# A change to a kernel

A Trainium2 kernel in Tile for eight cores. Each change is traced through the code before it is run; then its result is given, and at the end why.

## The inputs

From the reference program:

~~~python
kernel_name = 'mk_adj_ffn_d1_adj_r2_b35186'
~~~

The reference program's inputs, by name, type and shape, before any split over the cores:

~~~text
x: bfloat16 [10000, 128]
adj: bfloat16 [10000, 10000]
L0_gnn_item_feat: bfloat16 [10000, 128]
L0_gnn_W_item: bfloat16 [128, 128]
L0_gnn_b_item: bfloat16 [128]
L0_gnn_W_user: bfloat16 [128, 128]
L0_gnn_b_user: bfloat16 [128]
L0_ffn_Wg: bfloat16 [128, 8]
L0_ffn_bg: bfloat16 [8]
L0_ffn_bias: bfloat16 [8]
L0_ffn_W1: bfloat16 [8, 128, 256]
L0_ffn_b1: bfloat16 [8, 256]
L0_ffn_W2: bfloat16 [8, 256, 128]
L0_ffn_b2: bfloat16 [8, 128]
~~~

## The kernel

This version passes the check below.

~~~python
from contextlib import ExitStack
import concourse.tile as tile
from concourse import bass, mybir
from concourse.expressions import smax
from concourse.libnrt import CoreAddress, get_dma_mask_from_physical, logical_to_physical_core_id
BF = mybir.dt.bfloat16
F32 = mybir.dt.float32
U32 = mybir.dt.uint32
ACTF = mybir.ActivationFunctionType
ALU = mybir.AluOpType
POOL, SP = mybir.EngineType.Pool, mybir.EngineType.SP
R = 1264
PRE = 112
QW = 2496
Q3 = 8720
N = 10000
EPS = 1e-5
GROUPS = [[0], [1, 2], [3, 4], [5, 6], [7, 8], [9]]
LAST = len(GROUPS) - 1
FOLD = LAST + 1 - 1
ON_ACT = [8, 8, 8, 8, 0, 0]
CHAIN = [-1.0, 2.7, -0.4, 3.9, 7.7, 8.2]
EXPERT = [-0.2, 3.7, 0.4, 6.9, 8.8, 10.8]
MAIN = [0.0, 1.0, 2.0, 3.0, 4.0, 2.2, 7.4, 8.0, 6.9, 8.9]
GRAIN = 0.05
RELU_V = [1] * len(GROUPS)
SUM_P = [0] * len(GROUPS)
UNITS = [(0, 10), (10, 10), (20, 10), (30, 10)]
class Task:
    def __init__(self, name, engines, fn, deps=(), acq=None, rel=(), prio=0.0):
        self.name, self.engines, self.fn, self.deps = name, engines, fn, [d for d in deps if d is not None]
        self.acq, self.rel, self.prio = acq, rel, prio
        self.start = self.end = self.engine = None
HOP = {"DMA": 1.4}
TICK, SPARE = 3.4, 0.7
def list_schedule(tasks, slots, free):
    slots = {k: [0.0] * n for k, n in slots.items()}
    joint, users, left, ready = {}, {}, {}, []
    def arm(t):
        at = {e: 0.0 for e in t.engines}
        for d in t.deps:
            for e in at:
                at[e] = max(at[e], d.end + (0.0 if d.engine in ("PE", "DMA") and d.engine in at else HOP.get(d.engine, 0.2)))
        ready.append((t, at))
    for t in tasks:
        left[t] = len(t.deps)
        for d in t.deps:
            users.setdefault(d, []).append(t)
        if not t.deps:
            arm(t)
    order = []
    while ready:
        best = None
        for item in ready:
            t, at = item
            if t.acq:
                if not slots[t.acq]:
                    continue
                slot = min(slots[t.acq])
            else:
                slot = 0.0
            for e, dur in t.engines.items():
                st = max(at[e], slot, free.get(e, 0.0))
                key = (round((st + (dur if len(t.engines) > 1 else 0.0)) / GRAIN), t.prio, st)
                if best is None or key < best[0]:
                    best = (key, item, e, st, st + dur)
        assert best, [t.name for t, _ in ready][:10]
        _, item, e, st, end = best
        t = item[0]
        ready.remove(item)
        t.start, t.end, t.engine = st, end, e
        free[e] = end
        if t.acq:
            slots[t.acq].remove(min(slots[t.acq]))
        for pool, group, n in t.rel:
            done = joint.setdefault(group, [])
            done.append(end + 0.15)
            if len(done) == n:
                slots[pool].append(max(done))
        order.append(t)
        for u in users.get(t, ()):
            left[u] -= 1
            if not left[u]:
                arm(u)
    assert len(order) == len(tasks)
    order.sort(key=lambda t: t.start)
    return order
def idle(order, first):
    pe = [t for t in order if t.engine == "PE"]
    gaps = {None: pe[0].start - first}
    for a, b in zip(pe, pe[1:]):
        near = sum(max(0.0, min(t.end, a.end + TICK) - max(t.start, a.end - TICK)) for t in pe)
        if b.start - a.end > 0.25 and near < 2 * TICK * SPARE:
            gaps[a] = 0.6 * (b.start - a.end)
    return gaps
def input_shard_spec():
    return {}
def kernel(tc, ins, outs):
    import numpy as np
    nc = tc.nc
    adj, x, F = ins["adj"], ins["x"], ins["L0_gnn_item_feat"]
    out = outs[0]
    pid_a = nc.gpsimd.partition_id()
    rowA = nc.gpsimd.snap(pid_a * R, min_val=0, max_val=7 * R)
    rowPA = nc.gpsimd.snap(smax(pid_a * R - PRE, 0), min_val=0, max_val=7 * R - PRE)
    with ExitStack() as es:
        cpool = es.enter_context(tc.sbuf_pool(name="const", bufs=1))
        apool = es.enter_context(tc.sbuf_pool(name="adjp", bufs=6))
        tpool = es.enter_context(tc.sbuf_pool(name="tp", bufs=5))
        wpool = es.enter_context(tc.sbuf_pool(name="work", bufs=4))
        hpool = es.enter_context(tc.sbuf_pool(name="hid", bufs=4))
        ypool = es.enter_context(tc.sbuf_pool(name="ysum", bufs=2))
        ps_g = es.enter_context(tc.psum_pool(name="psg", bufs=2))
        ps_h = es.enter_context(tc.psum_pool(name="psh", bufs=2))
        ps_y = es.enter_context(tc.psum_pool(name="psy", bufs=2))
        ps_m = es.enter_context(tc.psum_pool(name="psm", bufs=2))
        es.enter_context(tc.manual_schedule())
        def C(shape, dt, name):
            return cpool.tile(shape, dt, name=name)
        table = np.zeros((128, 144), dtype=mybir.dt.np(BF))
        table[:, 0:128] = np.eye(128)
        table[:, 128:144] = np.tile(np.arange(8, dtype=np.float32), (128, 1)).view(mybir.dt.np(BF))
        tab_d = nc.inline_tensor(table, name="table_d")
        tab = C([128, 144], BF, "tab")
        ident, iota = tab[:, 0:128], tab[:, 128:144].bitcast(F32)
        xt = C([128, 10, 128], BF, "xt")
        edge = [C([128, 4, 640], BF, f"edge{q}") for q in range(4)]
        w2 = C([128, 2, 128], BF, "w2")
        ft = C([128, 40, 260], BF, "ft")
        bib = C([3, 128], BF, "bib")
        sT = C([3, 10, 128], BF, "sT")
        zer = C([128, 130], BF, "zer")
        brow = C([8, 256], BF, "brow")
        b2 = C([8, 128], BF, "b2")
        b1r = C([128, 2048], BF, "b1r")
        wg = C([128, 8], BF, "wg")
        gb2 = C([128, 2, 8], BF, "gb2")
        gb = C([128, 8], F32, "gb")
        W1 = C([128, 8, 256], BF, "W1")
        W2 = C([128, 8, 256], BF, "W2")
        mhalf = C([128, 10], F32, "mhalf")
        nc.gpsimd.memset(mhalf[:], -0.5)
        nc.vector.memset(ft[:, :, 0:2], 1.0)
        nc.vector.memset(ft[:, :, 258:260], 1.0)
        nc.vector.memset(ft[96:120, 20, :], 0.0)
        nc.vector.memset(sT[:], 1.0)
        nc.vector.memset(zer[:], 0.0)
        nc.vector.memset(b1r[:], 0.0)
        recv = [C([128, 7, len(g) * 128], BF, f"recv{i}") for i, g in enumerate(GROUPS[:-1])] + [C([PRE // 4, 7, 4, 128], BF, "recvl")]
        def urows(t):
            if t == 9:
                return (rowP, 1, 128)
            js = next(js for js in GROUPS if t in js)
            return (rowN + js[0] * 128 + t - js[0], len(js), 128)
        def load_f(q):
            b0, nb = UNITS[q]
            for a in range(4):
                n = 9 if (q == 3 and a < 3) else nb
                c0 = a * QW + b0 * 64 if (a < 3 or b0 < 20) else Q3 + (b0 - 20) * 64
                k = int(a == 3 and b0 == 20)
                nc.sync.dma_start(out=ft[32 * a:32 * a + 32, b0 + k:b0 + n, 2:258],
                                  in_=F[c0 + 64 * k:c0 + n * 64, :].rearrange("(b i t) d -> i b (t d)", i=32, t=2))
                if k:
                    nc.sync.dma_start(out=ft[120:128, b0, 2:258], in_=F[c0 + 48:c0 + 64, :].rearrange("(i t) d -> i (t d)", t=2))
        chunks = {}
        def load_part(t, q, w):
            at = apool.tile([128, 4, 1280], BF, name="at") if w == 2 else edge[q]
            r0, step, cnt = urows(t)
            for k in range(w):
                chunks[t, q + k] = at[:, :, 640 * k:640 * k + 640]
            for a in range(4):
                n = w * 640 - (64 if (q + w == 4 and a < 3) else 0)
                c0 = a * QW + q * 640 if (a < 3 or q < 2) else Q3 + (q - 2) * 640
                src = adj[bass.ds(r0, 128, step=step) if step > 1 else bass.ds(r0, 128), c0:c0 + n]
                nc.sync.dma_start(out=at[32 * a:32 * a + 32, :, 0:n], in_=src.rearrange("(u n) j -> u n j" if t == 9 else "(n u) j -> u n j", u=32),
                                  cond=(pid > 0) if t == 9 else None)
        load_f(0)
        pid = nc.sync.partition_id()
        rowN = nc.sync.snap(pid * R, min_val=0, max_val=7 * R)
        rowP = nc.sync.snap(smax(pid * R - PRE, 0), min_val=0, max_val=7 * R - PRE)
        nc.gpsimd.dma_start(out=tab[:], in_=tab_d[:, :])
        nc.gpsimd.dma_start(out=w2[:, 0, :], in_=ins["L0_gnn_W_item"][:, :])
        nc.gpsimd.dma_start(out=w2[:, 1, :], in_=ins["L0_gnn_W_user"][:, :])
        pos = 0
        while pos < 9:
            n = len(next(js for js in GROUPS if pos in js))
            m = n
            while pos + m < 9 and [pos + m + k for k in range(n)] in GROUPS:
                m += n
            src = x[bass.ds(rowA + pos * 128, 128 * m), :]
            if n == 1:
                nc.gpsimd.dma_start(out=xt[:, pos:pos + m, :], in_=src.rearrange("(g p) d -> p g d", p=128))
            else:
                nc.gpsimd.dma_start(out=xt[:, pos:pos + m, :].rearrange("p (g j) d -> p g (j d)", j=n), in_=src.rearrange("(g p j) d -> p g (j d)", p=128, j=n))
            pos += m
        nc.gpsimd.dma_start(out=xt[:, 9, :], in_=x[bass.ds(rowPA, 128), :].rearrange("(u n) d -> n u d", n=4))
        nc.gpsimd.dma_start(out=bib[0:2], in_=ins["L0_gnn_b_item"][None, :].broadcast_to([2, 128]))
        nc.gpsimd.dma_start(out=bib[2:3], in_=ins["L0_gnn_b_user"][None, :])
        nc.gpsimd.dma_start(out=wg[:], in_=ins["L0_ffn_Wg"][:, :])
        nc.gpsimd.dma_start(out=gb2[:, 0, :], in_=ins["L0_ffn_bg"][None, :].broadcast_to([128, 8]))
        nc.gpsimd.dma_start(out=gb2[:, 1, :], in_=ins["L0_ffn_bias"][None, :].broadcast_to([128, 8]))
        nc.gpsimd.dma_start(out=brow[:], in_=ins["L0_ffn_b1"][:, :])
        nc.gpsimd.dma_start(out=b2[:], in_=ins["L0_ffn_b2"][:, :])
        b1 = ins["L0_ffn_b1"][:, :]
        nc.gpsimd.dma_start(out=b1r[0:2, 0:2047], in_=bass.AP(b1.tensor, b1.offset, [[1, 2], [1, 2047]]))
        WT = C([128, 2, 128], BF, "WT")
        p = ps_m.tile([128, 2, 128], BF, name="m_ps")
        for i in range(2):
            nc.tensor.transpose(p[:, i, :], w2[:, i, :], ident)
        nc.scalar.copy(out=WT[:], in_=p[:])
        b1T = C([128, 2, 8], F32, "b1T")
        xnT = C([128, 10, 128], BF, "xnT")
        def norm_stats(src, js, tag):
            nt = len(js)
            st = wpool.tile([128, nt, 6], F32, name=f"st{tag}")
            mv = wpool.tile([128, nt, 2], F32, name=f"mv{tag}")
            for i, j in enumerate(js):
                nc.vector.bn_stats(out=st[:, i, :], in_=src(j))
            for i in range(nt):
                nc.vector.bn_aggr(out=mv[:, i, :], in_=st[:, i, :])
            ev = nc.vector if nt == 1 else nc.gpsimd
            ev.tensor_scalar(out=mv[:, :, 1:2], in0=mv[:, :, 1:2], scalar1=EPS, scalar2=None, op0=ALU.add)
            return mv
        def norm_rs(mv, nt, tag, power_only=False):
            rs = wpool.tile([128, nt, 2], F32, name=f"rs{tag}")
            nc.gpsimd.tensor_tensor(out=rs[:, :, 0:1], in0=mv[:, :, 1:2], in1=mhalf[:, 0:nt].unsqueeze(2), op=ALU.pow)
            if power_only:
                return rs
            nc.gpsimd.tensor_scalar(out=mv[:, :, 0:1], in0=mv[:, :, 0:1], scalar1=-1.0, scalar2=None, op0=ALU.mult)
            nc.gpsimd.tensor_tensor(out=rs[:, :, 1:2], in0=mv[:, :, 0:1], in1=rs[:, :, 0:1], op=ALU.mult)
            return rs
        def normalise(src, js, rs, tag):
            xn = wpool.tile([128, len(js), 128], BF, name=f"xn{tag}")
            for i, j in enumerate(js):
                nc.scalar.activation(out=xn[:, i, :], in_=src(j), func=ACTF.Identity, bias=rs[:, i, 1:2], scale=rs[:, i, 0:1])
            return xn
        tasks = []
        def task(name, engines, fn, deps=(), acq=None, rel=(), prio=0.0):
            t = Task(name, engines, fn, deps, acq, rel, prio)
            tasks.append(t)
            return t
        def mm(n):
            return (n / 1.95 + 2.5) / 1000
        cc = es.enter_context(tc.collective(replica_groups=[list(range(8))], shared_outs=[r[:] for r in recv], sems=len(GROUPS)))
        Ts = {}
        def transposes(t, q):
            at = chunks[t, q]
            T = tpool.tile([128, 10, 4, 64], BF, name="T")
            nb = 9 if q == 3 else 10
            nc.vector.transpose(T[:, 0:nb].rearrange("p b n u -> p n b u").bitcast(U32),
                                at[:, :, 0:nb * 64].rearrange("p n (b u) -> p n b u", u=64).bitcast(U32))
            if q == 3:
                nc.vector.transpose(T[96:128, 9].bitcast(U32), at[96:128, :, 576:640].bitcast(U32))
            Ts[t, q] = T
        Gs, summing = {}, [None]
        def open_sum(t):
            Gs[t] = ps_g.tile([128, 130], F32, name="G")
            nc.tensor.matmul(Gs[t][:], lhsT=zer[:, 0:128], rhs=zer[:], start=True, stop=False)
            summing[0] = t
        def keep_warm(us):
            t = summing[0]
            if t is None and "last" in Gs:
                for _ in range(int(us / 0.068)):
                    nc.tensor.matmul(Gs["last"][:], lhsT=zer[:, 0:128], rhs=zer[:], start=True, stop=True)
            elif t is not None:
                for _ in range(int(us / 0.068)):
                    nc.tensor.matmul(Gs[t][:], lhsT=zer[:, 0:128], rhs=zer[:], start=False, stop=False)
        def matmuls(t, q, half):
            T = Ts[t, q]
            if q == 0 and half == 0 and t not in Gs:
                open_sum(t)
            G = Gs[t]
            for b in range(5 * half, 5 * half + 5):
                p0 = 96 if (q == 3 and b == 9) else 0
                v = T[p0:128, b].rearrange("p n (u t) -> p (n u) t", t=2)
                last = q == 3 and b == 9
                nc.tensor.matmul(G[:, 0:129], lhsT=v[:, :, 0], rhs=ft[p0:128, 10 * q + b, 1:130], start=False, stop=False)
                nc.tensor.matmul(G[:, 1:130], lhsT=v[:, :, 1], rhs=ft[p0:128, 10 * q + b, 130:259], start=False, stop=last)
                if last:
                    summing[0] = None
        arrive, fload = {}, {}
        wload = None
        def load_w():
            nc.sync.dma_start(out=W1[:], in_=ins["L0_ffn_W1"][:, :, :].rearrange("e d h -> d e h"))
            nc.sync.dma_start(out=W2[:], in_=ins["L0_ffn_W2"][:, :, :].rearrange("e (p c) d -> p e (c d)", c=2))
        prev = None
        for t in range(10):
            w = 1 if t in (0, 9) else 2
            for q in range(0, 4, w):
                prev = task(f"load{t}.{q}", {"DMA": 1.98 * w + (0.0 if t else (0.9, 0.5, 0.0, 0.0)[q])}, lambda t=t, q=q, w=w: load_part(t, q, w), [prev], acq=f"edge{q}" if w == 1 else "at", prio=MAIN[t])
                for k in range(w):
                    arrive[t, q + k] = prev
                if t == 0 and q:
                    prev = fload[q] = task(f"F{q}", {"DMA": 1.98}, lambda q=q: load_f(q), [prev])
            if t == 1:
                prev = wload = task("W", {"DMA": 3.2}, load_w, [prev])
        small = {}
        at_ = None
        for n, dur in (("tab", 0.0), ("w2", 1.4), ("x0", 1.3), ("x2", 1.1), ("x8", 1.2), ("x9", 0.7), ("bi", 0.6), ("bu", 0.5), ("wg", 0.7), ("gb", 1.0), ("b1", 0.5), ("b2", 1.0), ("b1r", 0.5)):
            at_ = small[n] = task(n, {"SW": dur}, lambda: None, [at_])
        lnT = {}
        for js in ([0], [1, 2], [3, 4, 5, 6], [7, 8, 9]):
            d, n = {}, len(js)
            def st(js=js, d=d):
                d["mv"] = norm_stats(lambda j: xt[:, j, :], js, "a")
            def rs(js=js, d=d):
                d["rs"] = norm_rs(d["mv"], len(js), "a")
            def no(js=js, d=d):
                d["xn"] = normalise(lambda j: xt[:, j, :], js, d["rs"], "a")
            def tr(js=js, d=d):
                d["p"] = ps_m.tile([128, len(js), 128], BF, name="m_ps")
                for i in range(len(js)):
                    nc.tensor.transpose(d["p"][:, i, :], d["xn"][:, i, :], ident)
            def cp(js=js, d=d):
                nc.scalar.copy(out=xnT[:, js[0]:js[-1] + 1, :], in_=d["p"][:])
            a = task("ln", {"DVE": 0.36 + 0.235 * n}, st, [small["x0" if js[-1] < 2 else "x2" if js[-1] < 8 else "x9"]], prio=js[0])
            a = task("ln", {"POOL": 0.86 + 0.16 * n}, rs, [a], prio=js[0])
            a = task("ln", {"ACT": 0.39 * n}, no, [a], prio=js[0])
            a = task("ln", {"PE": mm(128) * n}, tr, [a], acq="m", prio=js[0])
            a = task("ln", {"ACT": 0.06 + 0.1 * n}, cp, [a], rel=[("m", ("ln", js[0]), 1)], prio=js[0])
            for j in js:
                lnT[j] = a
        bt = {}
        def b1a():
            bt["p"] = ps_m.tile([128, 2, 8], BF, name="m_ps")
            for k in range(2):
                nc.tensor.transpose(bt["p"][:, k, :], brow[:, k:256:2], ident[0:8, 0:8])
        def b1b():
            nc.scalar.copy(out=b1T[:], in_=bt["p"][:])
        b1t = task("b1", {"PE": 0.05}, b1a, [small["b1"]], acq="m")
        b1t = task("b1", {"ACT": 0.1}, b1b, [b1t], rel=[("m", "b1", 1)])
        gbt = task("gb", {"DVE": 0.07}, lambda: nc.vector.tensor_add(out=gb[:], in0=gb2[:, 0, :], in1=gb2[:, 1, :]), [small["gb"]])
        gsum, drained = {}, {}
        def drain(t):
            gt = gsum[t] = wpool.tile([128, 130], BF, name=f"gt{t % 2}")
            nc.scalar.copy(out=gt[:], in_=Gs[t][:])
        ptr = pmm = None
        for t in range(10):
            for q in range(4):
                w = 1 if t in (0, 9) else 2
                rel = [(f"edge{q}" if w == 1 else "at", ("at", t, q // w), w)]
                ptr = task(f"TR{t}.{q}", {"DVE": 1.40 if q < 3 else 1.47}, lambda t=t, q=q: transposes(t, q), [arrive[t, q], ptr], acq="T", rel=rel, prio=MAIN[t])
                for h in range(2):
                    pmm = task(f"MM{t}.{q}.{h}", {"PE": 10 * mm(129)}, lambda t=t, q=q, h=h: matmuls(t, q, h), [ptr, pmm, fload.get(q)],
                               acq="G" if q + h == 0 else None, rel=[("T", ("T", t, q), 1)] if h else [], prio=MAIN[t])
            drained[t] = task(f"DR{t}", {"ACT": 0.40}, lambda t=t: drain(t), [pmm], rel=[("G", ("G", t), 1)], prio=MAIN[t] - 2)
        sent = {}
        def store(g, home, tgt, queue):
            total = sum(bin(get_dma_mask_from_physical(logical_to_physical_core_id(home[0] + q, home[1]), tgt)).count("1") for q in range(1, 8))
            cc.wait_inc(cc.sems[g], total * (4 if g == LAST else 1), acquire=[recv[g][:]])
            js = GROUPS[g]
            if g < LAST:
                store_rows(R + 128 * js[0], 7, 128 * len(js), recv[g][:], queue)
            else:
                store_rows(R - PRE, 7, 512, recv[g][:].rearrange("p r n d -> p r (n d)"), queue)
        def store_rows(r0, n, w, src, queue):
            base = out[r0:N, :]
            dst = bass.AP(base.tensor, base.offset, [[w, src.shape[0]], [R * 128, n], [1, w]])
            queue.dma_start(out=dst, in_=src)
        def exchange(g, o):
            sent[g] = o
            late = g >= LAST - 1
            for arm in tc.SwitchCoreId([POOL, SP] if late else [POOL], n=128):
                r = arm.logical % 8
                home = arm.logical - r
                tgt = logical_to_physical_core_id(home, arm.node_id_4)
                if r:
                    peer = CoreAddress.from_physical(tgt)
                    mask = get_dma_mask_from_physical(arm.pa.phys, tgt)
                    pieces = [(recv[g][:, r - 1, :], o[:].rearrange("p j d -> p (j d)"))]
                    if g == LAST:
                        pieces = [(recv[g][:, r - 1, n, :], o[32 * n:32 * n + PRE // 4, 0, :]) for n in range(4)]
                    for dst, src in pieces:
                        cc.remote_dma(dst, src, remote_sem=cc.sems[g], pid=peer.pnc, routing_id=peer.rid, dma_engine_mask=mask)
                else:
                    queue = nc.sync if late else nc.gpsimd
                    if g == 0:
                        cc.wait_entry_barrier(synchronizes=[recv[0][:]])
                    js = GROUPS[g]
                    if g < LAST:
                        rows = out[128 * js[0]:128 * (js[-1] + 1), :]
                        queue.dma_start(out=rows.rearrange("(p j) d -> p j d", j=len(js)), in_=o[:])
                    for q in ([g - 1] if g else []) + ([g] if g == LAST else []):
                        store(q, (home, arm.node_id_4), tgt, queue)
        def post(g, before):
            js = GROUPS[g]
            nt = len(js)
            U = nt * 128
            pr, pe = CHAIN[g], EXPERT[g]
            na = ON_ACT[g]
            final = na == 0
            fold = g >= FOLD
            d = {"acc": 0}
            W = wpool.tile
            c128 = mm(128) * nt
            def psum(shape, dt):
                d["p"] = ps_m.tile(shape, dt, name="m_ps")
                return d["p"]
            def p1a():
                p = psum([128, 2, nt, 128], BF)
                for i, t in enumerate(js):
                    nc.tensor.transpose(p[:, 0, i, :], gsum[t][:, 1:129], ident)
                for i, t in enumerate(js):
                    nc.tensor.transpose(p[0:2, 1, i, :], gsum[t][:, 0:130:129], ident)
            def p1b():
                d["gT"] = W([128, nt, 128], BF, name="gT")
                nc.scalar.copy(out=d["gT"][:], in_=d["p"][:, 0])
                nc.scalar.copy(out=sT[0:2, js[0]:js[-1] + 1, :], in_=d["p"][0:2, 1])
            def p2a():
                p = psum([128, nt, 128], F32)
                for i, t in enumerate(js):
                    nc.tensor.matmul(p[:, i, :], lhsT=xnT[:, t, :], rhs=WT[:, 1, :], start=True, stop=False)
                    nc.tensor.matmul(p[:, i, :], lhsT=sT[:, t, :], rhs=bib[:], start=False, stop=False)
                    nc.tensor.matmul(p[:, i, :], lhsT=d["gT"][:, i, :], rhs=WT[:, 0, :], start=False, stop=True)
            def p2c():
                d["z"] = W([128, nt, 128], F32, name="z")
                nc.scalar.activation(out=d["z"][:], in_=d["p"][:], func=ACTF.Relu)
            def p2d():
                d["x1"] = W([128, nt, 128], F32, name="x1")
                nc.gpsimd.tensor_add(out=d["x1"][:], in0=d["z"][:], in1=xt[:, js[0]:js[-1] + 1, :])
            def p2e():
                d["mv"] = norm_stats(lambda i: d["x1"][:, i, :], list(range(nt)), "b")
            def p2b():
                d["x1"] = W([128, nt, 128], F32, name="x1")
                nc.vector.scalar_tensor_tensor(out=d["x1"][:], in0=d["p"][:], scalar=0.0, in1=xt[:, js[0]:js[-1] + 1, :], op0=ALU.max, op1=ALU.add)
                d["mv"] = norm_stats(lambda i: d["x1"][:, i, :], list(range(nt)), "b")
            def p3a():
                d["rs"] = norm_rs(d["mv"], nt, "b", final)
            def p3b():
                if not final:
                    d["xn2"] = normalise(lambda i: d["x1"][:, i, :], list(range(nt)), d["rs"], "b")
                    return
                d["xn2"] = W([128, nt, 128], BF, name="xnb")
                for i in range(nt):
                    nc.vector.tensor_scalar(out=d["xn2"][:, i, :], in0=d["x1"][:, i, :], scalar1=d["mv"][:, i, 0:1], scalar2=d["rs"][:, i, 0:1],
                                            op0=ALU.subtract, op1=ALU.mult)
            def p4a():
                p = psum([128, nt, 128], BF)
                for i in range(nt):
                    nc.tensor.transpose(p[:, i, :], d["xn2"][:, i, :], ident)
            def p4b():
                d["xT2"] = W([128, nt, 128], BF, name="xT2")
                nc.scalar.copy(out=d["xT2"][:], in_=d["p"][:])
            def p5a():
                p = psum([128, nt, 8], F32)
                for i in range(nt):
                    nc.tensor.matmul(p[:, i, :], lhsT=d["xT2"][:, i, :], rhs=wg[:], start=True, stop=True)
            def choose():
                I8 = d["I8"]
                cb = d["cb"] = W([128, 2, nt, 8], F32, name="cb")
                nc.vector.tensor_tensor(out=cb[:], in0=iota.unsqueeze(1).unsqueeze(1).broadcast_to([128, 2, nt, 8]),
                                        in1=I8[:, :, 0:2].rearrange("p n q -> p q n").unsqueeze(3).broadcast_to([128, 2, nt, 8]), op=ALU.is_equal)
            def p5b():
                L = W([128, nt, 8], F32, name="L")
                nc.vector.tensor_tensor(out=L[:], in0=d["p"][:], in1=gb[:].unsqueeze(1).broadcast_to([128, nt, 8]), op=ALU.add)
                M8 = W([128, nt, 8], F32, name="M8")
                I8 = W([128, nt, 8], U32, name="I8")
                for i in range(nt):
                    nc.vector.max(out=M8[:, i, :], in_=L[:, i, :])
                ws = d["ws"] = W([128, nt, 4], F32, name="ws")
                d["M8"] = M8
                if nt > 1:
                    nc.vector.tensor_sub(out=ws[:, :, 0:1], in0=M8[:, :, 1:2], in1=M8[:, :, 0:1])
                for i in range(nt):
                    nc.vector.max_index(out=I8[:, i, :], in_max=M8[:, i, :], in_values=L[:, i, :])
                d["I8"] = I8
                choose()
            def p6a():
                ws = d["ws"]
                if na:
                    d["ys"] = ypool.tile([128, na, nt, 128], BF, name="ys")
                d["o"] = W([128, nt, 128], BF, name="o")
                if nt > 1:
                    nc.scalar.activation(out=ws[:, :, 3:4], in_=ws[:, :, 0:1], func=ACTF.Sigmoid)
                    nc.scalar.activation(out=ws[:, :, 2:3], in_=ws[:, :, 0:1], func=ACTF.Sigmoid, scale=-1.0)
                else:
                    M8 = d["M8"]
                    for k in range(2):
                        nc.scalar.activation(out=ws[:, 0, 2 + k:3 + k], in_=M8[:, 0, 1 - k:2 - k], func=ACTF.Sigmoid, bias=M8[:, 0, k:k + 1], scale=-1.0)
            def p6b():
                ev = nc.vector if final else nc.gpsimd
                ws, cb = d["ws"], d["cb"]
                ev.tensor_tensor(out=cb[:], in0=cb[:], in1=ws[:, :, 2:4].rearrange("p n q -> p q n").unsqueeze(3).broadcast_to([128, 2, nt, 8]), op=ALU.mult)
                c = d["c"] = W([128, nt, 8], F32, name="c")
                ev.tensor_add(out=c[:], in0=cb[:, 0], in1=cb[:, 1])
                d["cbf"] = W([128, nt, 8], BF, name="cbf")
                ev.tensor_copy(out=d["cbf"][:], in_=c[:])
            def p7a():
                p = psum([8, nt, 128], BF)
                for i in range(nt):
                    nc.tensor.transpose(p[:, i, :], d["cbf"][:, i, :], ident)
            def p7b():
                d["cT"] = W([8, nt, 128], BF, name="cT")
                nc.scalar.copy(out=d["cT"][:], in_=d["p"][:])
            def p8a():
                p = psum([128, nt, 128], F32)
                for i in range(nt):
                    nc.tensor.matmul(p[:, i, :], lhsT=d["cT"][:, i, :], rhs=b2[:], start=True, stop=True)
            def target():
                d["acc"] += 1
                return d["o"] if final and d["acc"] == 9 else d["x1"]
            def p8c():
                d["yb"] = W([128, nt, 128], BF, name="yb")
                nc.scalar.copy(out=d["yb"][:], in_=d["p"][:])
            def p8d():
                nc.gpsimd.tensor_add(out=d["x1"][:], in0=d["x1"][:], in1=d["yb"][:])
            def p8b():
                nc.vector.tensor_tensor(out=target()[:], in0=d["x1"][:], in1=d["p"][:], op=ALU.add)
            def w1(e):
                ph = d["ph", e] = ps_h.tile([128, 2, U], F32, name="ph")
                d["h", e] = hpool.tile([128, 2, U], BF, name="h")
                if fold:
                    nc.tensor.matmul(ph[:].rearrange("p k u -> p (k u)"), lhsT=b1r[:, 256 * e:256 * e + 256:2],
                                     rhs=ident[:, 0:2].unsqueeze(2).broadcast_to([128, 2, U]), start=True, stop=False)
                for k in range(2):
                    nc.tensor.matmul(ph[:, k, :], lhsT=W1[:, e, k:256:2], rhs=d["xT2"][:].rearrange("p j u -> p (j u)"), start=not fold, stop=k == 1 or not fold)
            def relu(e, k, self):
                ph, h = d["ph", e], d["h", e]
                if fold:
                    if self.engine == "DVE":
                        nc.vector.tensor_scalar(out=h[:], in0=ph[:], scalar1=0.0, scalar2=None, op0=ALU.max)
                    else:
                        nc.scalar.activation(out=h[:], in_=ph[:], func=ACTF.Relu)
                    return
                if self.engine == "DVE":
                    nc.vector.tensor_scalar(out=h[:, k, :], in0=ph[:, k, :], scalar1=b1T[:, k, e:e + 1], scalar2=0.0, op0=ALU.add, op1=ALU.max)
                else:
                    nc.scalar.activation(out=h[:, k, :], in_=ph[:, k, :], func=ACTF.Relu, bias=b1T[:, k, e:e + 1], scale=1.0)
            def spare():
                return ps_g.tile([128, 130], F32, name="G")
            def ymm(e):
                py = d["py", e] = spare()[:, 0:128].unsqueeze(1) if g == LAST and e % 3 == 2 else ps_y.tile([128, nt, 128], F32, name="py")
                for i in range(nt):
                    for k in range(2):
                        nc.tensor.matmul(py[:, i, :], lhsT=d["h", e][:, k, 128 * i:128 * i + 128], rhs=W2[:, e, 128 * k:128 * k + 128], start=(k == 0), stop=(k == 1))
            def acc(e):
                py = d["py", e]
                o = target() if e >= na else None
                for i in range(nt):
                    c = d["c"][:, i, e:e + 1]
                    if e >= na:
                        nc.vector.scalar_tensor_tensor(out=o[:, i, :], in0=py[:, i, :], scalar=c, in1=d["x1"][:, i, :], op0=ALU.mult, op1=ALU.add)
                    else:
                        nc.scalar.activation(out=d["ys"][:, e, i, :], in_=py[:, i, :], func=ACTF.Copy, scale=c)
            def fin(w):
                ys = d["ys"]
                if w:
                    nc.gpsimd.tensor_add(out=ys[:, 0:w], in0=ys[:, 0:w], in1=ys[:, w:2 * w])
                else:
                    nc.gpsimd.tensor_add(out=d["o"][:], in0=d["x1"][:], in1=ys[:, 0])
            def rel(n):
                return [("m", (g, n), 1)]
            acopy = 0.06 + 0.1 * nt
            a = task("p1a", {"PE": 2 * c128}, p1a, [drained[t] for t in js] + [before], acq="m", prio=pr)
            a = task("p1b", {"ACT": 2 * acopy}, p1b, [a], rel=rel(1), prio=pr)
            a = task("p2a", {"PE": 3 * c128}, p2a, [a] + [lnT[t] for t in js], acq="m", prio=pr)
            if SUM_P[g]:
                a = task("p2c", {"ACT": acopy}, p2c, [a], rel=rel(2), prio=pr)
                a = task("p2d", {"POOL": 0.13 + 0.243 * nt}, p2d, [a], prio=pr)
                a = task("p2e", {"DVE": 0.28 * nt + 0.1}, p2e, [a], prio=pr)
            else:
                a = task("p2b", {"DVE": 0.52 + 0.43 * nt}, p2b, [a], rel=rel(2), prio=pr)
            a = task("p3a", {"POOL": (0.35 if final else 0.86) + 0.16 * nt}, p3a, [a], prio=pr)
            a = task("p3b", {"DVE": 0.06 + 0.2 * nt} if final else {"ACT": 0.39 * nt}, p3b, [a], prio=pr)
            a = task("p4a", {"PE": c128}, p4a, [a], acq="m", prio=pr)
            x2 = a = task("p4b", {"ACT": acopy}, p4b, [a], rel=rel(4), prio=pr)
            a = task("p5a", {"PE": 0.03 * nt}, p5a, [a], acq="m", prio=pr)
            a = task("p5b", {"DVE": 0.46 + 0.25 * nt}, p5b, [a, gbt], rel=rel(5), prio=pr)
            a = task("p6a", {"ACT": 0.19}, p6a, [a], acq="ys" if na else None, prio=pr)
            cc_ = a = task("p6b", {"DVE": 0.49} if final else {"POOL": 0.71}, p6b, [a], prio=pr)
            a = task("p7a", {"PE": c128 + 0.1}, p7a, [a], acq="m", prio=pr)
            a = task("p7b", {"ACT": acopy}, p7b, [a], rel=rel(7), prio=pr)
            a = task("p8a", {"PE": c128 + 0.1}, p8a, [a], acq="m", prio=pr)
            if na == 8:
                a = task("p8c", {"ACT": acopy}, p8c, [a], rel=rel(8), prio=pr)
                done = [task("p8d", {"POOL": 0.13 + 0.243 * nt}, p8d, [a], prio=pr)]
            else:
                done = [task("p8b", {"DVE": 0.07 + 0.13 * nt}, p8b, [a], rel=rel(8), prio=pr)]
            aw = ay = None
            def ybank(e):
                return "G" if g == LAST and e % 3 == 2 else "y"
            for e in range(8):
                aw = task(f"w{e}", {"PE": (4 if fold else 2) * mm(U)}, lambda e=e: w1(e), [x2, aw, wload, small["b1r"] if fold else b1t], acq="h", prio=pe + 0.02)
                rs = []
                for k in range(1 if fold else 2):
                    dur = {"ACT": 0.05 + 0.213 * nt, "DVE": 0.064 + 0.267 * nt} if fold else {"ACT": 0.145 + 0.107 * nt, "DVE": 0.128 + 0.133 * nt}
                    if not RELU_V[g]:
                        del dur["DVE"]
                    r = task(f"r{e}", dur, None, [aw], rel=[("h", (g, "h", e), 1 if fold else 2)], prio=pe + 0.02)
                    r.fn = lambda e=e, k=k, r=r: relu(e, k, r)
                    rs.append(r)
                ay = task(f"y{e}", {"PE": 2 * c128}, lambda e=e: ymm(e), rs + [ay], acq=ybank(e), prio=pe)
                done.append(task(f"a{e}", {"DVE": 0.263 * nt} if e >= na else {"ACT": 0.251 * nt}, lambda e=e: acc(e), [ay, cc_], rel=[(ybank(e), (g, "y", e), 1)], prio=pe + 0.01))
            if na:
                for w in (4, 2, 1, 0):
                    if 2 * w > na:
                        continue
                    done = [task("fin", {"POOL": 0.13 + 0.243 * nt * max(w, 1)}, lambda w=w: fin(w), done, prio=pe, rel=[] if w else [("ys", (g, "ys"), 1)])]
            return task("send", {"POOL": 3.0}, lambda: exchange(g, d["o"]), done, prio=pr)
        sends = [None] * 4
        for g in range(len(GROUPS)):
            sends.append(post(g, sends[g]))
        order = list_schedule(tasks, {"at": 6, "edge0": 1, "edge1": 1, "edge2": 1, "edge3": 1, "T": 5, "G": 2, "m": 2, "h": 2, "y": 2, "ys": 2},
                              {"DMA": 3.4, "DVE": 4.0, "ACT": 6.0, "POOL": 9.8, "PE": 6.0, "SW": 3.5})
        gaps = idle(order, 5.0)
        open_sum(0)
        keep_warm(gaps.pop(None) * 0.62)
        for t in order:
            t.fn()
            if t.name == "DR9":
                Gs["last"] = ps_g.tile([128, 130], F32, name="G")
            if t in gaps:
                keep_warm(gaps[t])
~~~

## The check

Each version is built for the chip and then run in the instruction-level simulator with its race detector on. The run must end, and the outputs must be finite and agree with the reference within bounds. A version can fail by a data race, a semaphore race, a deadlock, NaN or inf, wrong values, a read of memory that it has not written, or a refusal by the build. The simulator fills memory that was never written with NaN and refuses most reads of bytes that still belong to an earlier tile. Tile gives a tile its slot at its first write; tiles of one tag take their slots in the order in which the code first writes them, while other ready work may be reordered; a deadlock over slots is found when the kernel is built. The race detector takes semaphore waits and drains, with what follows from them, as order. Queue order serves between TensorE's matmuls and transposes, except in the row-tile case below; on another engine it does not order a compute instruction's write after an earlier compute instruction's read, whatever the distance. It also counts as data races, when nothing orders them, two engines on one PSUM bank and 32-partition quadrant, reads included; two matmuls from different row tiles of one tiling mode into one bank and quadrant; and two Pool instructions in which different Q7 cores both read or both write the same 16 partitions, the cores being counted from each operand's start partition. A wait on an engine's compute instruction covers its earlier compute instructions. Most reads of SBUF or PSUM bytes last written under another tensor's name are refused, padding included.

## Change 1, to the kernel above

~~~diff
--- before.py
+++ after.py
@@ -15,16 +15,16 @@
 Q3 = 8720
 N = 10000
 EPS = 1e-5
-GROUPS = [[0], [1, 2], [3, 4], [5, 6], [7, 8], [9]]
+GROUPS = [[0], [1], [2], [3], [4], [5], [6], [7], [8], [9]]
 LAST = len(GROUPS) - 1
 FOLD = LAST + 1 - 1
-ON_ACT = [8, 8, 8, 8, 0, 0]
-CHAIN = [-1.0, 2.7, -0.4, 3.9, 7.7, 8.2]
-EXPERT = [-0.2, 3.7, 0.4, 6.9, 8.8, 10.8]
-MAIN = [0.0, 1.0, 2.0, 3.0, 4.0, 2.2, 7.4, 8.0, 6.9, 8.9]
+ON_ACT = [2, 8, 8, 8, 8, 8, 4, 4, 0, 0]
+CHAIN = [-2.5, 1.1, 1.6, 0.7, 4.4, 3.0, 5.5, 8.2, 6.3, 10.0]
+EXPERT = [-1.6, 1.4, 2.6, 2.0, 2.6, 2.7, 6.6, 8.1, 10.0, 8.8]
+MAIN = [0.0, -1.5, 3.1, 3.6, 3.8, 5.5, 6.4, 6.3, 8.8, 8.7]
 GRAIN = 0.05
-RELU_V = [1] * len(GROUPS)
-SUM_P = [0] * len(GROUPS)
+RELU_V = [1, 1, 0, 1, 0, 1, 1, 0, 0, 1]
+SUM_P = [0, 0, 0, 1, 0, 1, 1, 0, 1, 0]
 UNITS = [(0, 10), (10, 10), (20, 10), (30, 10)]
 class Task:
     def __init__(self, name, engines, fn, deps=(), acq=None, rel=(), prio=0.0):
~~~

### Trace

**Step 1. The hunk.** There is one hunk, in constants.
- `GROUPS` goes from six groups to ten singletons. It touches `recv`, `cc.sems`, `urows`, the x loads, `nt`, `U` and `exchange`. `LAST` and `FOLD` become 9.
- `ON_ACT` sets `na` per group: the `ys` shape, the engine of `acc`, the `fin` tree, `final`.
- `CHAIN`, `EXPERT`, `MAIN` are priorities, so they set issue order.
- `RELU_V` 0 takes DVE from some relus.
- `SUM_P` 1 takes p2c/p2d/p2e in groups 3, 5, 6, 8, with new tag `z`.

**Step 2. Row mapping.** Does each tile still see matching adj, x and out rows?
- x loop: pos=0, n=1; m grows while `pos + m < 9` and `[m]` is in `GROUPS`, so m=9. One DMA moves 1152 rows from rowA; 7·1264+1152 = 10000, in bounds. With "(g p) d -> p g d", partition p of slot t holds row 128t+p.
- adj: `urows(4)` gives rowN+4·128+0, step 1, so row 128t+p as well. t=9 returns early, as before.
- out: group 4 writes `out[512:640]`, "(p j) d" with j=1. `store_rows(R+512, 7, 128)` steps 128 elements per partition and R·128 per core.

The three maps agree.

**Step 3. Receive buffers and semaphores.** `recv` was (128+4·256)·7 = 8064 columns plus the last; it is now 9·128·7 = 8064. `sems=len(GROUPS)` gives ten. Group g in 1..8 stores g−1, and group 9 stores 8 and 9, so semaphores 0 to 9 each get one `wait_inc`. The ×4 stays with `g == LAST`, which alone sends four pieces. How the collective allocates ten semaphores is not printed.

**Step 4. Out-of-order sends.** `EXPERT[9]`=8.8 precedes `EXPERT[8]`=10.0. Could send 9 be issued before send 8, and hang? The home arm would wait for `sems[8]`, which only the seven peers raise. Their arms contain `remote_dma` and no wait on the home's store. The home's own rows 8 would follow on the same SP queue. It is late, not cyclic. Group 0, with the entry barrier, starts a whole adjacency tile ahead of group 1, so it stays first.

**Step 5. Accumulation counts.**
- Group 0, na=2: p8b and e=2..7 update x1 on DVE; e=0,1 fill `ys[:,0:2]`. `fin` skips w=4 and w=2, runs w=1 (`ys[0]+=ys[1]`), then w=0 writes o.
- Groups 6 and 7, na=4: w=2, 1, 0; ys slices 0:2 and 2:4 are both written.
- na=8: p8c/p8d, then w=4, 2, 1, 0.
- Groups 8 and 9, na=0: p8b plus eight acc make nine, and `d["acc"] == 9` sends the ninth to `o`.

Every term is summed once, whatever order p8b and the accs take.

**Step 6. The SUM_P path.** Are the operands legal? p2c is ScalarE reading PSUM and writing z in SBUF. p2d is Pool with z and xt, both SBUF, starting at partition 0, so no PSUM on Pool (the Trainium skill's PSUM page forbids it) and each Q7 core keeps its own 16 partitions. p2e then writes `d["mv"]` before p3a. z is written by p2c before p2d reads it; x1 by p2d before p2e. Group 8 is also `final`: p3b uses `mv[...,0:1]` unnegated, since `power_only` returns early. Consistent.

**Step 7. nt=1 branches.** p5b skips the `ws[:,:,0:1]` write; p6a then takes the M8 form and writes ws columns 2 and 3, the only ones p6b reads. `norm_stats` uses DVE for the epsilon. No unwritten column is read.

**Step 8. PSUM.** ph is [128,2,128] F32, 1 KiB in its own bank; unfolded, each k is a single `start=True` matmul. The skill's PSUM page says `first_mm` clears bits, not data, so k=0's result stays. Group 9's fold starts once on the whole [128,2,128] and adds both halves. If the two relus read one bank from ACT and DVE, Tile's bank tracking serialises them. Groups 8 and 9 share `py` by slot; two live `py` tiles never share a bank.

**Step 9. Work-pool slots.** Ten groups share four buffers per name. `sends = [None] * 4` with `post(g, sends[g])` makes p1a of g depend on send g−4, so one group per residue modulo 4 is live, at most four. gt0 serves t=0,2,4,6,8: DR8 needs p1a of group 0; DR9 needs p1a of group 1. Both are about eight adjacency tiles older. SBUF: nt is 1 everywhere, so work, ys and hid tiles shrink or stay; z adds 4·512 bytes. No space question.

**Step 10. ys and y slots.** p6a takes ys, of which there are two. Could a third group hold both y slots while waiting for ys? Tiles are spaced by four loads, 4·1.98 = 7.9 us; p6a to the last fin costs roughly 6 to 8 us, so two na=8 groups overlap and a third hardly does. The model itself asserts if it sticks.

**Step 11. hid slots, unmodelled.** `hpool` has 4 buffers, and the slot "h" covers only ph. If y0 and y1 hold both py slots while `acc(0)` waits for p6b, relus of e=2..5 fill four h tiles; an ACT relu of e=6 placed before `acc(0)` on ACT would wait for y2, which waits for `acc(0)`. That is a cycle. From p4b: p5a, p5b 0.71, p6a 0.19, p6b 0.71 and hops come to about 2.6 us, during which two ph slots allow about five experts. A transpose of 1.4 us ahead of p5b could lengthen it. Dropping DVE relus in groups 2, 4 and 7 slows the run-ahead, to about 0.5 us per expert on ACT; DVE relus compete with the same transposes that delay p5b. Group 0 of the earlier version had this shape (nt=1, na=8). The page cannot settle the exact order; the suspicion remains possible, not shown.

**Step 12. The last G tile.** `Gs["last"]` takes one of two ps_g slots after DR9; spare y2 and y5 of group 9 take turns in the other, y5 waiting for acc 2, which needs nothing from y5. No cycle.

**Step 13. Weighing.** Mapping, sums, semaphore counts and operand rules close. The likeliest fault would be a slot deadlock through `hpool`, next the ys/y hold. The riskiest new access is Pool's p2d read of z, closed by p2c as its dependency and first writer. The forecast is a pass, with deadlock as the main alternative.

Verdict before the run: it passes the check (chance of passing: 69 in 100).

### Result

The version deadlocked.

~~~text
concourse.bass_interp.DeadlockException: Deadlock detected!
Tile h_1596 (needed by I-1613, InstActivation from kernel.py::528) is waiting for a slot of tag 'h' (without tag= or offset=, a tile's tag is its name) of pool 'hid' (bufs=4); all of that tag's slots are held by h_1506, h_1514, h_1547, h_1551.
Tile py_1625 (needed by I-1626, InstMatmult from kernel.py::535) is waiting for a slot of tag 'py' (without tag= or offset=, a tile's tag is its name) of pool 'psy' (bufs=2); all of that tag's slots are held by py_1493, py_1500.
Tile at_2565 (needed by I-2566, InstDMACopy from kernel.py::175) is waiting for a slot of tag 'at' (without tag= or offset=, a tile's tag is its name) of pool 'adjp' (bufs=6); all of that tag's slots are held by at_1566, at_1675, at_1806, at_2076, at_2182, at_2454.
If the tiles on a line above must be live at the same time, raise bufs= for their tag or give some of them another tag.
Core 0, ins I-1620, InstActivation from kernel.py::544 deadlocked waiting for instruction I-1613, InstActivation from kernel.py::528 to start in instruction I-1620
Core 0, ins I-1621, InstActivation from kernel.py::544 deadlocked waiting for instruction I-1620, InstActivation from kernel.py::544 to start in instruction I-1621
Core 0, ins I-1624, InstActivation from kernel.py::528 deadlocked waiting for instruction I-1621, InstActivation from kernel.py::544 to start in instruction I-1624
Core 0, ins I-1624, InstActivation from kernel.py::528 deadlocked waiting for instruction I-1613, InstActivation from kernel.py::528 to start in instruction I-1624
Core 0, ins I-1627, InstMatmult from kernel.py::535 deadlocked waiting for instruction I-1626, InstMatmult from kernel.py::535 to start in instruction I-1627
Core 0, ins I-1629, InstMatmult from kernel.py::535 deadlocked waiting for instruction I-1626, InstMatmult from kernel.py::535 to start in instruction I-1629
Core 0, ins I-1632, InstTensorCopy from kernel.py::494 deadlocked waiting for instruction I-1624, InstAc
~~~

## Trying a fix

Step 11. Four `h` tiles fill `hid`; ScalarE relu I-1613 wants `h_1596`, ahead of I-1620 and I-1621 at line 544, likely the accs freeing `py_1493` and `py_1500`. `py_1625` waits for those. This repair supplies the `h` slots that `list_schedule` never counts; its "h" means `ph`.

~~~diff
--- before.py
+++ after.py
@@ -109,5 +109,5 @@
         tpool = es.enter_context(tc.sbuf_pool(name="tp", bufs=5))
         wpool = es.enter_context(tc.sbuf_pool(name="work", bufs=4))
-        hpool = es.enter_context(tc.sbuf_pool(name="hid", bufs=4))
+        hpool = es.enter_context(tc.sbuf_pool(name="hid", bufs=24))
         ypool = es.enter_context(tc.sbuf_pool(name="ysum", bufs=2))
         ps_g = es.enter_context(tc.psum_pool(name="psg", bufs=2))
~~~

Twenty-four buffers hold every expert of three groups, so a relu no longer waits behind a blocked y product; the planned order is untouched. At 512 bytes each they take 12288 bytes against 4096 in the passing version, while single-tile groups save 8192 in work tiles less 2048 for z, and 4096 in ys: 2048 fewer in total. The remaining risk is a second fault, in the out-of-order sends or PSUM sharing, that the early deadlock hid. Chance of passing: 84 in 100.

The patched version passed the check.

The pass confirms that more `hid` slots end the deadlock; 4 were too few. The patch cures the fault in this order, at 10240 more bytes of `hid` per partition than change 1 without it (24·512 against 4·512), which is 8192 more than the `hid` of the passing version; it was not run on a chip. The total in the try leaves out the small tiles such as `cb`, `c`, `L` and `M8`, which shrink too, so the saving is a little larger. It is no bound for every order: "a relu no longer waits" holds for three groups, but four can be live, with 32 `h` tiles. Another place, not tried, is `list_schedule`, with a slot that `ymm` releases.

## Why change 1 failed

The rule is that a slot model protects only the pools it counts. In `list_schedule`, "h" is released by the relus and stands for `ph`; an `h` tile lives on until `ymm`, and nothing stands for that. So the plan may put a relu that has no `h` slot ahead of ScalarE accs that must free a `py` slot, while the `ymm` that would free an `h` slot waits for that `py`. The earlier kernel also had `bufs=4`: its order likely placed the accs in time. Which of the new constants ended that is not shown.

On a chip. The build stops while the instructions are being ordered, so no program exists and nothing reaches a chip.

The trace in hindsight. Step 11 went wrong in its weighing. It drew the right ring, then closed with "The page cannot settle the exact order; the suspicion remains possible, not shown".

The order follows from the page: `list_schedule` is deterministic, and every duration, slot and priority is given, so the hand simulation was long but available. Its own estimate also gave hardly any margin. At 0.504 us per ACT-only expert, 2.6 us is about 5.2 experts, and the ring needs a seventh to begin; with relus on both engines, about 0.26 us each, a `ph` slot turns over in about 0.75 us (w1 0.136, hop 0.2, relu 0.26, release 0.15), so the two slots give an expert every 0.37 us and 2.6 us is about 7 before contention. It also counted one group only, while `hid` and `psy` are shared by all groups in flight. The earlier group 0, offered as comfort, had other priorities. Its list of groups without DVE relus, 2, 4 and 7, leaves out group 8, whose accs are on DVE.

Step 10 says "four loads, 4·1.98"; tiles 1 to 8 take two loads of 3.96, the same 7.92 us. Step 4 has the home arm wait for `sems[8]`; `cc.wait_inc` holds no engine, and the store that reads `recv[8]` waits for the count, so its conclusion stands. Step 13 then ranked a pass above the one open ring.

To carry over. When group sizes or priorities change in a kernel ordered by its own slot model, list each pool that the model does not count or whose tiles outlive the modelled release, here `hid` against "h". Then work the schedule through until it is shown that no write waiting for a slot is queued ahead of the work that must free one.
